# A change to a kernel

A Trainium2 kernel in raw Bass. Each change is traced through the code before it is run; then its result is given, and at the end why.

## The inputs

From the reference program:

~~~python
kernel_name = 'mk_pixart_resid_d1_seqx_r4_3f8715'
~~~

The reference program's inputs, by name, type and shape:

~~~text
x: float32 [16, 128, 256]
ctx_1024: float32 [16, 128, 256]
condB_tau: float32 [16]
fside_BxS2_0: float32 [16, 128]
L0_xcond_Wq: float32 [256, 256]
L0_xcond_bq: float32 [256]
L0_xcond_Wk: float32 [256, 256]
L0_xcond_bk: float32 [256]
L0_xcond_Wv: float32 [256, 256]
L0_xcond_bv: float32 [256]
L0_xcond_Wo: float32 [256, 256]
L0_xcond_bo: float32 [256]
L0_ffn_W1: float32 [8, 256, 1024]
L0_ffn_b1: float32 [8, 1024]
L0_ffn_W2: float32 [8, 1024, 256]
L0_ffn_b2: float32 [8, 256]
L0_ffn_Wr: float32 [256, 8]
L0_ffn_br: float32 [8]
~~~

## The kernel

This version passes the check below. Parts that the changes do not touch are left out, as marked.

~~~python
import concourse.bass as bass
from concourse import mybir
from contextlib import ExitStack
P = 128
B, S, D = 16, 128, 256
KT = D // P
H, DK = 16, 16
E, F = 8, 1024
FC = F // P
T = B * S
G = B // 2
SMALL = 4
TW = 2 * P
NT = (2 * T - E) // TW + E
NS = 2 * NT
EPS = 1e-5
fp32 = mybir.dt.float32
fp16 = mybir.dt.float16
i32 = mybir.dt.int32
ALU = mybir.AluOpType
ACT = mybir.ActivationFunctionType
AX = mybir.AxisListType
def known(t):
    return isinstance(t, int)
def moe_block_kernel(nc, x, ctx_in, tau, side, Wq, bq, Wk, bk, Wv, bv, Wo, bo,
                     W1, b1, W2, b2, Wr, br, out):
    stack = ExitStack()
    with stack:
        def sb(name, shape, dt=fp32):
            return stack.enter_context(nc.sbuf_tensor(name, shape, dt))
        def sem(name):
            return stack.enter_context(nc.semaphore(name))
        q_dram = nc.dram_tensor("q_dram", (2, H // 4, 2, 3, DK, 4 * S), fp16, kind="Internal").ap()
        k_dram = nc.dram_tensor("k_dram", (2, H // 4, 2, 3, DK, 4 * S), fp16, kind="Internal").ap()
        delta_dram = nc.dram_tensor("delta_dram", (2, B, S), fp16, kind="Internal").ap()
        rows_dram = nc.dram_tensor("rows_dram", (2, E + 4, D), fp16, kind="Internal").ap()
        xn2_dram = nc.dram_tensor("xn2_dram", (T + P, D), fp32, kind="Internal").ap()
# ... lines 38 to 74 left out
        QK = sb("QK", [P, 2, 2, H // 2, 2 * S], fp16)
        V = sb("V", [P, 2, 2, 2, H, DK + 1], fp16)
        PT = sb("PT", [P, 3 * 1024])
# ... lines 78 to 92 left out
        QS, KS = QK[:, 0, :, :, :], QK[:, 1, :, :, :]
# ... lines 94 to 100 left out
        PH, PL = [PT[:, r * 1024:(r + 1) * 1024].bitcast(fp16).rearrange("p (h n) -> p h n", n=S) for r in (1, 2)]
# ... lines 102 to 128 left out
        banks = [stack.enter_context(nc.psum_tensor(f"bank{i}", [P, 512], fp32)) for i in range(8)]
        psS, psST, pA, pB = banks[0:2], banks[2:4], banks[4], banks[5]
        pT6 = banks[6][:, 0:256].rearrange("p (k n) -> p k n", k=KT)
        pY6 = banks[6][:, 256:512]
# ... lines 133 to 155 left out
        def wait(eng, name, n):
            if not known(n) or n > 0:
                eng.wait_ge(s[name] if isinstance(name, str) else name, n)
        def own_wait(eng, name, n):
            if known(n):
                eng.wait_ge(s[name], n)
            else:
                n = eng.to_reg(n)
                eng.wait_ge(s["const_ready"], 1)
                eng.wait_ge(s[name], n)
        def chain(eng, name, base=0):
            k = [0]
            def link(ins):
                k[0] += 1
                ins.then_inc(s[name], 1)
                eng.wait_ge(s[name], base + k[0])
            return link
        def attention_steps(eng, step):
            for t in range(3):
                step(t, t % 2)
            with eng.Fori(1, 3) as i:
                step(i * 2 + 1, 1)
                step(i * 2 + 2, 0)
            for t in range(G - 1, G + 2):
                step(t, t % 2)
        def batch_in(t, bb, late):
            return not known(t) or 0 <= 2 * t - 2 + bb - late < B
        def expert_steps(eng, step):
            for t in range(4):
                step(t, t % 2)
            with eng.Fori(2, (NT - 2) // 2) as i:
                step(i * 2, 0)
                step(i * 2 + 1, 1)
            for t in range((NT - 2) // 2 * 2, NT + 2):
                step(t, t % 2)
        def has(t, lo, hi):
            return not known(t) or lo <= t < hi
        ROWS = 3 * DK + 2
        def head_of(place):
            u, j = place // 4, 4 * (place // 8) + place % 4
            return 8 * (j % 2) + 2 * (j // 2) + u % 2
        @block.sync
        def _(sp):
            def load_x(g):
                wait(sp, "xn_ready", g)
                own_wait(sp, "xb_ready", g)
                sp.dma_start(xin[:, :, :], x[bass.ds(g * 2, 2), :, :].rearrange("b s d -> s b d"))\
                  .then_inc(x_loaded, 16)
            def load_ctx(g):
                own_wait(sp, "cT_ps", g)
                sp.dma_start(cin[:, :, :], ctx_in[bass.ds(g * 2, 2), :, :].rearrange("b s d -> s b d"))\
                  .then_inc(c_loaded, 16)
            def load_w(e, n):
                wait(sp, "w_lo", 4 * e + n - 1)
                if n < 2:
                    src = W1[bass.ds(e, 1), n * P:(n + 1) * P, :].rearrange("e p n -> p (e n)")
                    dst = stage[:, n % 2, :]
                else:
                    src = W2[bass.ds(e, 1), (n - 2) * 512:(n - 1) * 512, :]\
                        .rearrange("e (c p) d -> p (e c) d", p=P)
                    dst = stage[:, n % 2, :].rearrange("p (c d) -> p c d", d=D)
                sp.dma_start(dst, src).then_inc(w_loaded[n % 2], 16)
            def rows(v):
                return v.rearrange("(a n) -> a n", a=1)
# ... lines 220 to 253 left out
            def put_x1(b, bb):
                sp.wait_ge(s["x1_ready"], b + 1)
                sp.dma_start(out[bass.ds(b * S, S), :], x1[:, bb, :]).then_inc(x1_stored[bb], 16)
            def put_xn2(b, bb):
                sp.wait_ge(s["xn2_ready"], b + 1)
                sp.dma_start(xn2_dram[bass.ds(b * S, S), :], xn2[:, bb, :]).then_inc(xn2_stored[bb], 16)
            def store_parts(dram, p, parts, name):
                for r, n in enumerate(parts):
                    sp.dma_start(dram[p, :, :, r].rearrange("j a i n -> (j a) i n"),
                                 qkc[:, n, :, :].rearrange("p k n -> p (k n)")).then_inc(s[name], 16)
            def load_stacks(dst, dram, p):
                for par in range(2):
                    sp.dma_start(dst[64 * par:64 * par + 3 * DK, p, :, :].rearrange("p (j c) n -> p j (c n)", c=2),
                                 dram[p, :, par].rearrange("j r i n -> (r i) j n")).then_inc(stack_ready[p], 16)
            def load_deltas(t, p):
                wait(sp, "st_ps", 8 * (t - 1))
                for par in range(2):
                    r = 64 * par + 3 * DK
                    src = delta_dram[:, bass.ds(t * 2, 2), :].rearrange("r b n -> r (b n)")
                    sp.dma_start(KS[r:r + 2, p, :, :],
                                 src.unsqueeze(1).to_broadcast([2, H // 2, 2 * S]))\
                      .then_inc(stack_ready[p], 16)
# ... lines 276 to 316 left out
            def rstd_1(g):
                link = chain(pool, "c_rs1", g)
                own_wait(pool, "ln1_stats", g + 1)
                link(pool.tensor_scalar(rs1[:, 0, :], mv1[:, :, 1], EPS, None, ALU.add))
                pool.tensor_tensor(rs1[:, 1, :], rs1[:, 0, :], nhalf[:, :], ALU.pow).then_inc(s["rstd1"], 1)
# ... lines 322 to 342 left out
            def iota(dst, pattern, base, mult):
                return pool.iota(dst, pattern, base=base, channel_multiplier=mult,
                                 allow_small_or_imprecise_dtypes=True)
# ... lines 346 to 351 left out
            def piece_lo(e, n):
                h, l = ((w1h, w1l), (w2h, w2l))[n // 2]
                at = bass.ds(e * (KT * F) + (n % 2) * 1024, 1024)
                own_wait(pool, "w_hi", 4 * e + n + 1)
                pool.tensor_tensor(l[:, at], stage[:, n % 2, :], h[:, at], ALU.subtract).then_inc(s["w_lo"], 1)
            def x_plus_bo(g, p):
                pool.wait_ge(x_loaded, 16 * (g + 1))
                wait(pool, "x1_ready", 2 * g - 2)
                pool.tensor_tensor(xb[:, p, :, :], xin[:, :, :],
                                   bob[:, :].unsqueeze(1).to_broadcast([P, 2, D]), ALU.add)\
                    .then_inc(s["xb_ready"], 1)
            def exp_lo(b, u):
                pool.wait_ge(s["exp_done"], 4 * b + u + 1)
                pool.tensor_tensor(PL[:, 4 * u:4 * u + 4, :].rearrange("p h n -> p (h n)"), P32[:, u % 2, :],
                                   PH[:, 4 * u:4 * u + 4, :].rearrange("p h n -> p (h n)"), ALU.subtract)\
                    .then_inc(pl_ready[u], 1)
            def rstd_2(b):
                link = chain(pool, "c_rs2", b)
                own_wait(pool, "ln2_stats", b + 1)
                link(pool.tensor_scalar(rs2[:, 0:1], mv2[:, 1:2], EPS, None, ALU.add))
                pool.tensor_tensor(rs2[:, 1:2], rs2[:, 0:1], nhalf[:, 0:1], ALU.pow).then_inc(s["rstd2"], 1)
# ... lines 373 to 396 left out
            def gather(j, p):
                wait(pool, "gT_ps", j - 1)
                pool.tensor_copy(idxg[:, 2 * p:2 * p + 2], slot_rows[:, bass.ds(j * 2, 2)]).then_inc(s["idxg_ready"], 1)
                own_wait(pool, "idxg_ready", j + 1)
                for i in range(2):
                    pool.indirect_dma_start(out=xs[p][:, i, :], out_offset=None, in_=xn2_dram,
                                            in_offset=bass.IndirectOffsetOnAxis(ap=idxg[:, 2 * p + i:2 * p + i + 1], axis=0))\
                        .then_inc(rows_in[p], 16)
            def scatter(j, p):
                pool.wait_ge(s["yy_ready"], j + 1)
                wait(pool, "added", 32 * j)
                pool.tensor_copy(idxs, slot_rows[:, bass.ds(j * 2, 2)]).then_inc(s["idxs_ready"], 1)
                own_wait(pool, "idxs_ready", j + 1)
                for i in range(2):
                    if i:
                        own_wait(pool, "added", 32 * j + 16)
                    pool.indirect_dma_start(out=out, out_offset=bass.IndirectOffsetOnAxis(ap=idxs[:, i:i + 1], axis=0),
                                            in_=yw[p][:, i, :], in_offset=None, compute_op=ALU.add)\
                        .then_inc(s["added"], 16)
            gather(0, 0)
            gather(1, 1)
            def step(t, p):
                if has(t, 0, NT - 2):
                    gather(t + 2, p)
                if has(t, 2, NT + 2):
                    scatter(t - 2, p)
# ... lines 423 to 425 left out
        def _(act):
            def copy(dst, src):
                return act.activation(dst, src, ACT.Copy)
# ... lines 429 to 433 left out
            def piece_hi(e, n):
                at = bass.ds(e * (KT * F) + (n % 2) * 1024, 1024)
                act.wait_ge(w_loaded[n % 2], 32 * e + 16 * (n // 2 + 1))
                copy((w1h, w2h)[n // 2][:, at], stage[:, n % 2, :]).then_inc(s["w_hi"], 1)
            def x_hi(g):
                act.wait_ge(s["xT_ps"], g + 1)
                copy(xT[:, 0, :, :], pA[:, :].rearrange("p (k n) -> p k n", k=KT)).then_inc(s["xh_ready"], 1)
            def ctx_hi(g):
                act.wait_ge(s["cT_ps"], g + 1)
                copy(xT[:, 2, :, :], pB[:, :].rearrange("p (k n) -> p k n", k=KT)).then_inc(s["ch_ready"], 1)
            def qk_hi(g, n, ps, name):
                act.wait_ge(s[name + "_ps"], g + 1)
                wait(act, name + "_stored", 48 * g)
                copy(qkc[:, n, :, :], ps[:, :].rearrange("p (k n) -> p k n", k=KT)).then_inc(s[name + "h_ready"], 1)
            def v_hi(g, p):
                act.wait_ge(s["v_ps"], g + 1)
                wait(act, "po_ps", 2 * (g - 1))
                copy(V[:, 0, p, :, :, 0:DK], pA[:, :].rearrange("p (b h d) -> p b h d", b=2, d=DK))\
                    .then_inc(s["vh_ready"], 1)
            def exps(b, u):
                if u == 0:
                    wait(act, "po_ps", b)
                wait(act, pl_ready[(u + 2) % 4], b + u // 2)
                act.wait_ge(s["st_ps"], 4 * b + u + 1)
                act.activation(P32[:, u % 2, :], psST[u % 2][:, :], ACT.Exp)
                act.activation(PH[:, 4 * u:4 * u + 4, :], psST[u % 2][:, :].rearrange("p (h n) -> p h n", h=4), ACT.Exp)\
                    .then_inc(s["exp_done"], 1)
            def oT_hi(b):
                act.wait_ge(s["oT_ps"], b + 1)
                copy(oT[:, 0, :, :], pT6).then_inc(s["oh_ready"], 1)
            def xn2_T(b):
                act.wait_ge(s["x2T_ps"], b + 1)
                copy(xn2T[:, :, :], pT6).then_inc(s["x2T_ready"], 1)
# ... lines 467 to 520 left out
        def _(dve):
# ... lines 522 to 526 left out
            def ln_1_stats(g):
                dve.wait_ge(x_loaded, 16 * (g + 1))
                for i in range(2):
                    ins = dve.bn_stats(st1[:, i, :], xin[:, i, :])
                ins.then_inc(s["c_ln1"], 1)
                own_wait(dve, "c_ln1", 2 * g + 1)
                for i in range(2):
                    ins = dve.bn_aggr(mv1[:, i, :], st1[:, i, :])
                ins.then_inc(s["ln1_stats"], 1)
            def ln_1(g):
                dve.wait_ge(s["rstd1"], g + 1)
                dve.tensor_tensor(rs1[:, 2, :], rs1[:, 1, :], tau4[:, bass.ds(g * 2, 2)], ALU.mult)\
                    .then_inc(s["c_ln1"], 1)
                dve.wait_ge(s["c_ln1"], 2 * g + 2)
                wait(dve, "xT_ps", g)
                for i in range(2):
                    ins = dve.tensor_scalar(xn[:, i, :], xin[:, i, :], mv1[:, i, 0:1], rs1[:, 2, i:i + 1],
                                            ALU.subtract, ALU.mult)
                ins.then_inc(s["xn_ready"], 1)
            def k2(v):
                return v.rearrange("p (k n) -> p k n", k=KT)
# ... lines 548 to 567 left out
            def x_lo(g):
                dve.wait_ge(s["xh_ready"], g + 1)
                dve.tensor_tensor(xT[:, 1, :, :], k2(pA[:, :]), xT[:, 0, :, :], ALU.subtract)\
                    .then_inc(s["xl_ready"], 1)
            def ctx_lo(g):
                dve.wait_ge(s["ch_ready"], g + 1)
                dve.tensor_tensor(xT[:, 3, :, :], k2(pB[:, :]), xT[:, 2, :, :], ALU.subtract)\
                    .then_inc(s["cl_ready"], 1)
            def qk_lo(g, n, ps, name):
                dve.wait_ge(s[name + "h_ready"], g + 1)
                dve.tensor_tensor(qkc[:, n + 1, :, :], k2(ps[:, :]), qkc[:, n, :, :], ALU.subtract)\
                    .then_inc(s[name + "l_ready"], 1)
            def v_lo(g, p):
                dve.wait_ge(s["vh_ready"], g + 1)
                dve.tensor_tensor(V[:, 1, p, :, :, 0:DK], pA[:, :].rearrange("p (b h d) -> p b h d", b=2, d=DK),
                                  V[:, 0, p, :, :, 0:DK], ALU.subtract).then_inc(s["vl_ready"], 1)
            def maxima(b, u):
                dve.wait_ge(s["s_ps"], 4 * b + u + 1)
                dve.reduce_max(mx[:, 4 * u:4 * u + 4], psS[u % 2][:, :].rearrange("p (h n) -> p h n", h=4),
                               AX.X).then_inc(s["m_red"], 1)
            def maxima_out(b):
                dve.wait_ge(s["m_red"], 4 * b + 4)
                wait(dve, "mT_ps", b)
                dve.tensor_scalar(mm[:, 0:H], mx[:, :], -1.0, None, ALU.mult).then_inc(s["c_mm"], 1)
                dve.wait_ge(s["c_mm"], b + 1)
                dve.scalar_tensor_tensor(out=mm[:, H:2 * H], in0=mx[:, :], scalar=-1.0, in1=mm[:, 0:H],
                                         op0=ALU.mult, op1=ALU.subtract).then_inc(s["mm_ready"], 1)
            def exp_lo(b, u):
                dve.wait_ge(s["exp_done"], 4 * b + u + 1)
                dve.tensor_tensor(PL[:, 4 * u:4 * u + 4, :].rearrange("p h n -> p (h n)"), P32[:, u % 2, :],
                                  PH[:, 4 * u:4 * u + 4, :].rearrange("p h n -> p (h n)"), ALU.subtract)\
                    .then_inc(pl_ready[u], 1)
            def heads_out(b):
                dve.wait_ge(s["po_ps"], b + 1)
                dve.reciprocal(rec[:, :], pO[:, :, DK]).then_inc(s["c_on"], 1)
                dve.wait_ge(s["c_on"], b + 1)
                wait(dve, "oT_ps", b)
                dve.tensor_tensor(on[:, :, :], pO[:, :, 0:DK], rec[:, :].unsqueeze(2).to_broadcast([P, H, DK]),
                                  ALU.mult).then_inc(s["on_ready"], 1)
            def oT_lo(b):
                dve.wait_ge(s["oh_ready"], b + 1)
                dve.tensor_tensor(oT[:, 1, :, :], pT6, oT[:, 0, :, :], ALU.subtract).then_inc(s["ol_ready"], 1)
            def residual(b, bb, p):
                dve.wait_ge(s["y_ps"], b + 1)
                wait(dve, x1_stored[bb], 8 * (b - bb))
                dve.tensor_tensor(x1[:, bb, :], pY6, xb[:, p, bb, :], ALU.add).then_inc(s["x1_ready"], 1)
                dve.wait_ge(s["x1_ready"], b + 1)
                dve.bn_stats(st2[:, :], x1[:, bb, :]).then_inc(s["c_ln2"], 1)
                own_wait(dve, "c_ln2", b + 1)
                dve.bn_aggr(mv2[:, :], st2[:, :]).then_inc(s["ln2_stats"], 1)
            def ln_2(b, bb):
                dve.wait_ge(s["rstd2"], b + 1)
                wait(dve, xn2_stored[bb], 8 * (b - bb))
                dve.tensor_scalar(xn2[:, bb, :], x1[:, bb, :], mv2[:, 0:1], rs2[:, 1:2],
                                  ALU.subtract, ALU.mult).then_inc(s["xn2_ready"], 1)
            def score(b):
                dve.wait_ge(s["r_ps"], b + 1)
                dve.tensor_tensor(sc[:, :, bass.ds(b, 1)], pR.unsqueeze(2), brb[:, :].unsqueeze(2), ALU.add)\
                    .then_inc(s["sc_ready"], 1)
# ... lines 627 to 673 left out
            def over_experts(v):
                return v.rearrange("p e b -> p b e")
            def per_batch(v):
                return v.unsqueeze(1).to_broadcast([P, E, B])
# ... lines 678 to 701 left out
                                   vals[:, 1, :].rearrange("p (c b) -> p c b", c=2), ALU.subtract))
            ranks, counts = pA[:, 0:P], pA[:, P:2 * P]
            flat = [ra[:, i, :, :].rearrange("p e b -> p (e b)") for i in range(3)]
            dve.wait_ge(s["rank_ps"], 1)
            link(dve.tensor_tensor_scan(flat[0], notfirst[:, :], counts, 0.0, ALU.mult, ALU.add))
            link(dve.tensor_tensor(ra[:, 1, :, :], ra[:, 0, :, B - 1:B].to_broadcast([P, E, B]),
                                   steps[:, :].unsqueeze(1).to_broadcast([P, E, B]), ALU.is_gt))
            link(dve.reduce_sum(rc[:, 0, :], ra[:, 1, :, :], AX.X))
            link(dve.tensor_tensor_scan(rc[:, 1, :], onesh[:, 0:E], rc[:, 0, :], 0.0, ALU.mult, ALU.add))
            link(dve.tensor_tensor(rc[:, 2, :], rc[:, 1, :], rc[:, 0, :], ALU.subtract))
            link(dve.tensor_tensor(flat[0], flat[0], counts, ALU.subtract))
            link(dve.tensor_tensor(flat[0], flat[0], ranks, ALU.add))
            link(dve.scalar_tensor_tensor(out=ra[:, 2, :, :], in0=rc[:, 2, :].unsqueeze(2).to_broadcast([P, E, B]),
                                          scalar=float(TW), in1=ra[:, 0, :, :], op0=ALU.mult, op1=ALU.add))
            for k in range(2):
                link(dve.tensor_tensor(ra[:, k, :, :], hot[:, k, :, :], ra[:, 2, :, :], ALU.mult))
                link(dve.reduce_sum(pos[:, k, :], over_experts(ra[:, k, :, :]), AX.X))
            link(dve.tensor_copy(posi[:, 0, :], pos[:, :, :].rearrange("p c b -> p (c b)")))
            link(dve.tensor_scalar(posi[:, 1, :], posi[:, 0, :], 7, None, ALU.arith_shift_right))
            link(dve.tensor_scalar(posi[:, 2, :], posi[:, 0, :], P - 1, None, ALU.bitwise_and))
            link(dve.tensor_copy(posf[:, :, :], posi[:, 1:3, :]))
            link(dve.tensor_tensor(hot_tile, tile_no[:, :].unsqueeze(1).to_broadcast([P, 2 * B, NS]),
                                   posf[:, 0, :].unsqueeze(2).to_broadcast([P, 2 * B, NS]), ALU.is_equal))
            for v in range(3):
                dve.tensor_tensor(hot_val[:, :, v, :], hot_tile,
                                  vals[:, v, :].unsqueeze(2).to_broadcast([P, 2 * B, NS]), ALU.mult)
            dve.tensor_tensor(hot_slot, slot_no[:, :].unsqueeze(1).to_broadcast([P, 2 * B, P]),
                              posf[:, 1, :].unsqueeze(2).to_broadcast([P, 2 * B, P]), ALU.is_equal)\
                .then_inc(s["hot_ready"], 1)
            link(dve.tensor_tensor(tile_e, rc[0:1, 1, :].unsqueeze(1).to_broadcast([1, NT, E]),
                                   tile_no[0:1, 0:NT].unsqueeze(2).to_broadcast([1, NT, E]), ALU.is_le))
            link(dve.reduce_sum(tile_f, tile_e, AX.X))
            link(dve.tensor_scalar(tile_exp, tile_f, float(E - 1), None, ALU.min))
            dve.wait_ge(s["slot_ps"], 1)
            link(dve.tensor_copy(slot_t[:, :, :], pB[:, 0:2 * NS].rearrange("p (a j) -> p a j", a=2)))
            link(dve.tensor_tensor(slot_w, slot_t[:, 1, :], pB[:, 2 * NS:3 * NS], ALU.add))
            link(dve.tensor_scalar(slot_t[:, 1, :], slot_t[:, 0, :], 0.0, part_no[:, 0:1], ALU.is_equal, ALU.mult))
            dve.scalar_tensor_tensor(out=slot_rows[:, :], in0=slot_t[:, 0, :], scalar=float(T),
                                     in1=slot_t[:, 1, :], op0=ALU.add, op1=ALU.add).then_inc(s["routed"], 1)
            def step(t, p):
                if has(t, 0, NT):
                    dve.wait_ge(s["gh_ready"], t + 1)
                    dve.tensor_tensor(xT[:, 2 * p + 1, :, :], k2((pA, pB)[p][:, :]), xT[:, 2 * p, :, :],
                                      ALU.subtract).then_inc(s["gl_ready"], 1)
                if has(t, 1, NT + 1):
                    j, q = t - 1, 1 - p
                    wait(dve, "yy_ps", j - 1)
                    for u in range(4):
                        dve.wait_ge(s["gelu_done"], 4 * j + u + 1)
                        parts = [v[q][:, 2 * u:2 * u + 2, :].rearrange("p c n -> p (c n)") for v in (hh, hl)]
                        dve.tensor_copy(parts[0], hid[u]).then_inc(s["hh_done"], 1)
                        own_wait(dve, "hh_done", 4 * j + u + 1)
                        dve.tensor_tensor(parts[1], hid[u], parts[0], ALU.subtract).then_inc(s["hl_done"], 1)
                if has(t, 2, NT + 2):
                    j = t - 2
                    dve.wait_ge(s["yy_ps"], j + 1)
                    wait(dve, "added", 32 * (j - 1))
                    for i in range(2):
                        ins = dve.tensor_scalar(yw[p][:, i, :], banks[6 + p][:, i * D:(i + 1) * D],
                                                slot_w[:, bass.ds(j * 2 + i, 1)], None, ALU.mult)
                    ins.then_inc(s["yy_ready"], 1)
            expert_steps(dve, step)
        @block.tensor
        def _(pe):
            def split_product(ps, lhs, rhs, first=True, last=True):
                for k in range(KT):
                    for i, (a, b_) in enumerate(((0, 0), (0, 1), (1, 0))):
                        ins = pe.matmul(ps, lhs(a, k), rhs(b_, k), start=first and k == 0 and i == 0,
                                        stop=last and k == KT - 1 and i == 2)
                return ins
            wa = (wah, wal)
            pe.wait_ge(s["ident_ready"], 1)
            pe.wait_ge(s["wa_loaded"], 64)
            for n in range(4):
                for k in range(KT):
                    for a in range(2):
                        ins = pe.transpose(banks[n][:, k * D + a * P:k * D + (a + 1) * P],
                                           stage[:, n // 2, (n % 2) * 512 + a * D + k * P:(n % 2) * 512 + a * D + (k + 1) * P], ident[:, :])
                ins.then_inc(s["wT_ps"], 1)
            pe.wait_ge(s["bcols_loaded"], 16)
            pe.transpose(pA[:, 0:E * FC], bias_rows[0:E * FC, :], ident[0:E * FC, 0:E * FC]).then_inc(s["bc_ps"], 1)
            def turn_x(g):
                pe.wait_ge(s["xn_ready"], g + 1)
                wait(pe, "vl_ready", g)
                if known(g) and g == 0:
                    pe.wait_ge(s["bc_ready"], 1)
                for k in range(KT):
                    for i in range(2):
                        ins = pe.transpose(pA[:, (2 * k + i) * P:(2 * k + i + 1) * P],
                                           xn[:, i, k * P:(k + 1) * P], ident[:, :])
                ins.then_inc(s["xT_ps"], 1)
            def turn_ctx(g):
                pe.wait_ge(c_loaded, 16 * (g + 1))
                wait(pe, "kl_ready", g)
                for k in range(KT):
                    for i in range(2):
                        ins = pe.transpose(pB[:, (2 * k + i) * P:(2 * k + i + 1) * P],
                                           cin[:, i, k * P:(k + 1) * P], ident[:, :])
                ins.then_inc(s["cT_ps"], 1)
            def project_q(g):
                pe.wait_ge(s["xl_ready"], g + 1)
                for c in range(KT):
                    o = pA[:, c * 2 * S:(c + 1) * 2 * S]
                    split_product(o, lambda a, k: wa[a][:, 0, k, c * P:(c + 1) * P],
                                  lambda a, k: xT[:, a, k, :], last=False)
                    if known(g) and g == 0:
                        pe.wait_ge(s["tau_ready"], 1)
                    ins = pe.matmul(o, qrow[:, c * P:(c + 1) * P],
                                    trow[:, bass.ds(g * 2, 2)].unsqueeze(2).to_broadcast([3, 2, S]),
                                    start=False, stop=True)
                ins.then_inc(s["q_ps"], 1)
            def project_k(g):
                pe.wait_ge(s["cl_ready"], g + 1)
                for c in range(KT):
                    o = pB[:, c * 2 * S:(c + 1) * 2 * S]
                    split_product(o, lambda a, k: wa[a][:, 1, k, c * P:(c + 1) * P],
                                  lambda a, k: xT[:, 2 + a, k, :], last=False)
                    ins = pe.matmul(o, kvrow[:, 0, c * P:(c + 1) * P], onesh[0:2, 0:1].to_broadcast([2, 2 * S]),
                                    start=False, stop=True)
                ins.then_inc(s["k_ps"], 1)
            def project_v(g, i):
                if i == 0:
                    pe.wait_ge(s["ql_ready"], g + 1)
                o = pA[:, i * D:(i + 1) * D]
                split_product(o, lambda a, k: xT[:, 2 + a, k, i * S:(i + 1) * S],
                              lambda a, k: wa[a][:, 2, k, :], last=False)
                ins = pe.matmul(o, onesh[0:2, :], kvrow[:, 1, :], start=False, stop=True)
                if i == 1:
                    ins.then_inc(s["v_ps"], 1)
            def scores(b, bb, p, u, keys_first):
                r = 64 * (u % 2)
                ps = (psST if keys_first else psS)[u % 2]
                wait(pe, "exp_done" if keys_first else "m_red", 4 * b + u - 1)
                for i in range(4):
                    j = 4 * (u // 2) + i
                    q = QS[r:r + ROWS, p, j, bb * S:(bb + 1) * S]
                    k = KS[r:r + ROWS, p, j, bb * S:(bb + 1) * S]
                    o = ps[:, i * S:(i + 1) * S]
                    if keys_first:
                        pe.matmul(o, k, q, start=True, stop=False)
                        ins = pe.matmul(o, sel[:, 4 * u + i:4 * u + i + 1].to_broadcast([2 * H, S]), mT[:, :],
                                        start=False, stop=True)
                    else:
                        ins = pe.matmul(o, q, k, start=True, stop=True)
                ins.then_inc(s["st_ps" if keys_first else "s_ps"], 1)
            def values(b, bb, p, u):
                if u == 0:
                    wait(pe, "on_ready", b)
                pe.wait_ge(pl_ready[u], b + 1)
                for k in range(4 * u, 4 * u + 4):
                    h = head_of(k)
                    for w, r in ((PH, 0), (PH, 1), (PL, 0)):
                        ins = pe.matmul(pO[:, h, :], w[:, k, :], V[:, r, p, bb, h, :],
                                        start=(w is PH and r == 0), stop=(w is PL))
                if u == 3:
                    ins.then_inc(s["po_ps"], 1)
            def turn_heads(b):
                pe.wait_ge(s["on_ready"], b + 1)
                wait(pe, "sc_ready", b - 1)
                for k in range(KT):
                    ins = pe.transpose(pT6[:, k, :], on[:, :, :].rearrange("p h d -> p (h d)")[:, k * P:(k + 1) * P],
                                       ident[:, :])
                ins.then_inc(s["oT_ps"], 1)
            def out_product(b):
                pe.wait_ge(s["ol_ready"], b + 1)
                split_product(pY6, lambda a, k: oT[:, a, k, :], lambda a, k: wa[a][:, 3, k, :])\
                    .then_inc(s["y_ps"], 1)
            def turn_xn2(b, bb):
                pe.wait_ge(s["xn2_ready"], b + 1)
                wait(pe, "x1_ready", b + 2 if not known(b) else min(b + 2, B))
                for k in range(KT):
                    ins = pe.transpose(pT6[:, k, :], xn2[:, bb, k * P:(k + 1) * P], ident[:, :])
                ins.then_inc(s["x2T_ps"], 1)
            def route(b):
                pe.wait_ge(s["x2T_ready"], b + 1)
                for k in range(KT):
                    ins = pe.matmul(pR, xn2T[:, k, :], wr[:, k, :], start=(k == 0), stop=(k == KT - 1))
                ins.then_inc(s["r_ps"], 1)
            pe.wait_ge(s["small_in"], 16 * SMALL)
            pe.wait_ge(s["const_ready"], 1)
            pe.wait_ge(s["wT_lo"], 4)
            def stay_warm(ps, n):
                for _ in range(n):
                    pe.matmul(ps[:, :], identh[:, :], wah[:, 0, :, :].rearrange("p k n -> p (k n)"),
                              start=True, stop=True)
            def step(t, p):
                q = 1 - p
                for bb in range(2):
                    b = 2 * t - 2 + bb
                    new, att, ahead = has(t, 0, G), batch_in(t, bb, 0), batch_in(t, bb, -1)
                    r = q if bb == 0 else p
                    if att:
                        pe.wait_ge(s["mm_ready"], b + 1)
                        pe.transpose(pM[0:2 * H, :], mm[:, :], identh[:, :]).then_inc(s["mT_ps"], 1)
                    if new:
                        if bb == 0:
                            turn_x(t)
                        else:
                            project_v(t, 0)
                    if att:
                        stay_warm(psS[0], 0)
                        pe.wait_ge(s["mT_ready"], b + 1)
                        scores(b, bb, q, 0, True)
                    if bb == 0 and new:
                        turn_ctx(t)
                    if batch_in(t, bb, 1):
                        values(b - 1, 1 - bb, p if bb == 0 else q, 3)
                    if bb == 0 and new:
                        project_q(t)
                    if att:
                        scores(b, bb, q, 1, True)
                    if batch_in(t, bb, 1):
                        turn_heads(b - 1)
                    if new:
                        if bb == 0:
                            project_k(t)
                        else:
                            project_v(t, 1)
                    if ahead:
                        if bb == 1:
                            pe.wait_ge(stack_ready[p], 6 * 8 * (t - p) + 6 * 16)
                        scores(b + 1, 1 - bb, r, 0, False)
                    if att:
                        scores(b, bb, q, 2, True)
                        if bb == 0:
                            pe.wait_ge(s["vl_ready"], t)
                        values(b, bb, q, 0)
                    if ahead:
                        scores(b + 1, 1 - bb, r, 1, False)
                    if batch_in(t, bb, 1):
                        out_product(b - 1)
                    if att:
                        values(b, bb, q, 1)
                        scores(b, bb, q, 3, True)
                    if ahead:
                        scores(b + 1, 1 - bb, r, 2, False)
                        if att:
                            stay_warm(psST[0], 0)
                        scores(b + 1, 1 - bb, r, 3, False)
                    if batch_in(t, bb, 2):
                        turn_xn2(b - 2, bb)
                    if att:
                        values(b, bb, q, 2)
                    if batch_in(t, bb, 2):
                        if ahead:
                            stay_warm(psST[0], 0)
                        route(b - 2)
                    if ahead:
                        stay_warm(psST[0], 0)
            attention_steps(pe, step)
            pe.wait_ge(s["mask_ready"], 1)
            pe.matmul(pA[:, 0:P], trih[:, :], mask[:, :], start=True, stop=True)
            pe.matmul(pA[:, P:2 * P], onesh[:, :], mask[:, :], start=True, stop=True).then_inc(s["rank_ps"], 1)
            pe.wait_ge(s["hot_ready"], 1)
            for i in range(2 * B):
                ins = pe.matmul(pB[:, 0:3 * NS], hot_slot[:, i, :],
                                hot_val[:, i, :, :].rearrange("p v j -> p (v j)"),
                                start=(i == 0), stop=(i == 2 * B - 1))
            ins.then_inc(s["slot_ps"], 1)
            pe.wait_ge(s["w_lo"], 4 * E)
            pe.wait_ge(s["b2_moved"], 16)
            pe.wait_ge(s["routed"], 1)
            def step(t, p):
                q = 1 - p
                if has(t, 1, NT + 1):
                    e1 = pe.value_load(tile_exp[0:1, bass.ds(t - 1, 1)], min_val=0, max_val=E - 1)
                if has(t, 2, NT + 2):
                    e2 = pe.value_load(tile_exp[0:1, bass.ds(t - 2, 1)], min_val=0, max_val=E - 1)
                if has(t, 0, NT):
                    pe.wait_ge(rows_in[p], 16 * (t - p) + 32)
                    wait(pe, "gl_ready", t - 1)
                    for k in range(KT):
                        for i in range(2):
                            ins = pe.transpose((pA, pB)[p][:, (2 * k + i) * P:(2 * k + i + 1) * P],
                                               xs[p][:, i, k * P:(k + 1) * P], ident[:, :])
                    ins.then_inc(s["gT_ps"], 1)
                if has(t, 1, NT + 1):
                    j = t - 1
                    pe.wait_ge(s["gl_ready"], j + 1)
                    for u in range(4):
                        wait(pe, "gelu_done", 4 * j + u - 3)
                        for c in range(2):
                            at = (2 * u + c) * P
                            ins = split_product(banks[u][:, c * TW:(c + 1) * TW],
                                                lambda a, k: (w1h, w1l)[a][:, bass.ds(e1 * (KT * F) + k * F + at, P)],
                                                lambda a, k: xT[:, 2 * q + a, k, :])
                        ins.then_inc(s["h_ps"], 1)
                if has(t, 2, NT + 2):
                    j = t - 2
                    pe.wait_ge(s["hl_done"], 4 * j + 4)
                    wait(pe, "yy_ready", j - 1)
                    for i in range(2):
                        ps = banks[6 + p][:, i * D:(i + 1) * D]
                        pe.matmul(ps, onesh[0:2, :], b2r[:, bass.ds(e2 * D, D)], start=True, stop=False)
                        for c in range(FC):
                            for a, b_ in ((0, 0), (0, 1), (1, 0)):
                                ins = pe.matmul(ps, (hh, hl)[a][p][:, c, i * P:(i + 1) * P],
                                                (w2h, w2l)[b_][:, bass.ds(e2 * (FC * D) + c * D, D)],
                                                start=False, stop=(c == FC - 1 and a == 1))
                    ins.then_inc(s["yy_ps"], 1)
            expert_steps(pe, step)
_INS = ['x', 'ctx_1024', 'condB_tau', 'fside_BxS2_0', 'L0_xcond_Wq', 'L0_xcond_bq', 'L0_xcond_Wk', 'L0_xcond_bk',
        'L0_xcond_Wv', 'L0_xcond_bv', 'L0_xcond_Wo', 'L0_xcond_bo', 'L0_ffn_W1', 'L0_ffn_b1', 'L0_ffn_W2',
        'L0_ffn_b2', 'L0_ffn_Wr', 'L0_ffn_br']
def kernel(**inputs):
    import numpy as _np
    import concourse.bacc as _bacc
    from concourse import mybir as _mybir
    from concourse.bass_utils import run_bass_kernel_spmd as _run
    nc = _bacc.Bacc("TRN2", target_bir_lowering=False, num_devices=1)
    arrays, args = {}, []
    for name in _INS:
        a = _np.ascontiguousarray(inputs[name])
        arrays[f"in_{name}_dram"] = a
        args.append(nc.dram_tensor(f"in_{name}_dram", a.shape, _mybir.dt.from_np(a.dtype), kind="ExternalInput").ap())
    args.append(nc.dram_tensor("out_dram", (T + P, D), _mybir.dt.float32, kind="ExternalOutput").ap())
    moe_block_kernel(nc, *args)
    r = _run(nc, [arrays], core_ids=[0])
    return r.results[0]["out_dram"][0:T].reshape(B, S, D)
~~~

## The check

Each version is built for the chip and then run in the instruction-level simulator with its race detector on. The run must end, and the outputs must be finite and agree with the reference within bounds. A version can fail by a data race, a semaphore race, a deadlock, NaN or inf, wrong values, a read of memory that it has not written, or a refusal by the build. The simulator fills memory that was never written with NaN and refuses most reads of bytes that still belong to an earlier tile.

## Change 1, to the kernel above

~~~diff
--- before.py
+++ after.py
@@ -899,7 +899,7 @@
                         else:
                             project_v(t, 0)
                     if att:
-                        stay_warm(psS[0], 0)
+                        stay_warm(psS[0], 1)
                         pe.wait_ge(s["mT_ready"], b + 1)
                         scores(b, bb, q, 0, True)
                     if bb == 0 and new:
@@ -936,7 +936,7 @@
                     if ahead:
                         scores(b + 1, 1 - bb, r, 2, False)
                         if att:
-                            stay_warm(psST[0], 0)
+                            stay_warm(psST[0], 1)
                         scores(b + 1, 1 - bb, r, 3, False)
                     if batch_in(t, bb, 2):
                         turn_xn2(b - 2, bb)
@@ -944,10 +944,10 @@
                         values(b, bb, q, 2)
                     if batch_in(t, bb, 2):
                         if ahead:
-                            stay_warm(psST[0], 0)
+                            stay_warm(psST[0], 2)
                         route(b - 2)
                     if ahead:
-                        stay_warm(psST[0], 0)
+                        stay_warm(psST[0], 2)
             attention_steps(pe, step)
             pe.wait_ge(s["mask_ready"], 1)
             pe.matmul(pA[:, 0:P], trih[:, :], mask[:, :], start=True, stop=True)
~~~

### Trace

1. The diff, in order.
 - First site: `stay_warm(psS[0], 0)` becomes 1. One matmul writes all 512 fp32 columns of bank 0, before `scores(b, bb, q, 0, True)`.
 - Second site: `stay_warm(psST[0], 0)` becomes 1. One matmul writes bank 2, between `scores(b + 1, ..., 2, False)` and `scores(b + 1, ..., 3, False)`.
 - Third site: 0 becomes 2, on bank 2, before `route(b - 2)`.
 - Fourth site: 0 becomes 2, on bank 2, at the end of the half step.
 - All read `identh` and `wah[:, 0, :, :]`. No semaphore is added.

2. Operands. The moving view has KT*D = 512 columns and the output is 512 fp32 = 2 KiB, exactly one bank. `wah` is used by `project_q` as the fp16 high weight. PE waits `wT_lo` 4 and `const_ready` before `attention_steps`, and `identh` already serves the `mm` transpose. Both are used by the passing code at this phase, after those waits. Shape and size are legal.

3. First site: could bank 0 still be read by `maxima`? At b=4 it last held `scores(4, u=2, False)`. PE has just done `pe.wait_ge(s["mm_ready"], b + 1)`, that is 5. On DVE, `maxima_out(4)` waits `m_red` >= 20, so all four maxima of batch 4 are finished before `mm_ready` reaches 5. The next user, `scores(5, ..., 0, False)`, is on PE and opens with start=True; PE matmuls complete in program order. That wait closes the site.

4. Second site: who reads bank 2 last? `psST = banks[2:4]`, so u=0 and u=2 of the keys-first scores use bank 2. With b=4, PE order before the site is:
 - `scores(4, ..., 2, True)` writes bank 2 and raises `st_ps` to 19;
 - `values(4, ..., 0)` waits `pl_ready[0]` >= 5;
 - `scores(5, ..., 1, False)` waits `m_red` >= 20;
 - `values(4, ..., 1)` waits `pl_ready[1]` >= 5;
 - `scores(4, ..., 3, True)` waits `exp_done` >= 16+3-1 = 18;
 - `scores(5, ..., 2, False)` waits `m_red` >= 20+2-1 = 21;
 - the new matmul into bank 2.

5. Is the reader finished there? ACT `exps(4, 2)` waits `st_ps` >= 19, reads `psST[0][:, :]` twice (into `P32` and `PH`), then raises `exp_done` to 19. PE has waited only for 18, which covers u=0 and u=1. `pl_ready[1]` >= 5 also says only that u=1 was exponentiated. The wait that covers u=2 is `pl_ready[2]` >= 5 in `values(4, ..., 2)`, which follows the new matmul.

6. Could `m_red` >= 21 carry the order instead? That needs `maxima(5, 0)` on DVE, whose own wait is `s_ps` >= 21, raised by PE before `scores(4, 2, True)`. It would help only if DVE waited for `exp_done` 19 earlier in its queue. The DVE attention step and the split of `exp_lo` are left out; no printed line gives this order.

7. First and last trips. At t=1, bb=0, b=0: `exp_done` is waited to 2 while `exps(0, 2)` gives 3; same gap. In the loop, t=3 gives b=4 and b=5, as above. The last firing is b=14, since `ahead` needs b+1 < 16: waited 58, needed 59. At b=-1 `att` is false, so the site is skipped.

8. Consequence. A PE write to bank 2 and an ACT read of the same bank overlap, with all quadrants touched. The Trainium skill's PSUM page says that such a pair is not arbitrated and raises a collision. If the write wins, `exps` takes weight data in place of scores, but the unordered pair comes first.

9. Third and fourth sites. Both follow `values(b, bb, q, 2)` when `att` holds, which waits `pl_ready[2]` >= b+1; either `exp_lo` raises that after `exp_done` 4b+3, hence after both reads. The next `scores(b+1, ..., 0, True)` starts bank 2 afresh. At t=0, bb=1 nothing has been written for exponentials yet. These sites are sound, and waits are unchanged, so no hang arises.

10. Weighing. Sites one, three and four are covered by printed waits. Site two overwrites bank 2 one count of `exp_done` too early; only an unseen DVE order could cover it. The forecast is a data race on bank 2, first possible at b=0, with wrong values as the lesser alternative.

Verdict before the run: it fails with a data race (chance of passing: 22 in 100).

### Result

The version failed with a data race.

~~~text
PsumBankConflict: PSUM bank conflict (core 0): PE WRITE(bank2) and the earlier Activation READ(bank2) both use PSUM bank 2, partitions 0-31, and nothing orders them: the earlier instruction is Activation instruction #26 and engine PE is only synchronized with Activation instructions through #23.
Prior Instruction I-1088 : ACT Activation out=[dt.float16@PT_set+3072:[[6144, 128], [1, 512]]] in=[dt.float32@bank2_set:[[512, 128], [1, 512]], 0, 1, 0] func=ActivationFunctionType.Exp  update:S[exp_done]++1
Current Instruction I-3647 :  PE Matmult out=[dt.float32@bank2_set:[[512, 128], [1, 512]]] in=[dt.float16@wah_set:[[2048, 128], [1, 512]], dt.float16@identh_set:[[128, 128], [1, 128]]] start_tensor_calc=True stop_tensor_calc=True tile_size=(128, 128) tile_position=(0, 0) 
~~~

## Trying a fix

Steps 4 and 5 found it: "PE WRITE(bank2)" is the second site's `stay_warm(psST[0], 1)`, and "Activation READ(bank2)", #26, is the `PH` exponential of `exps(b, 2)`. PE's waits cover Activation only through #23. A repair needs a bank whose last readers PE already awaits: `psST[1]`, right after `values(b, bb, q, 1)`.

~~~diff
--- before.py
+++ after.py
@@ -933,9 +933,9 @@
                     if att:
                         values(b, bb, q, 1)
+                        if ahead:
+                            stay_warm(psST[1], 1)
                         scores(b, bb, q, 3, True)
                     if ahead:
                         scores(b + 1, 1 - bb, r, 2, False)
-                        if att:
-                            stay_warm(psST[0], 1)
                         scores(b + 1, 1 - bb, r, 3, False)
                     if batch_in(t, bb, 2):
~~~

Before the moved filler, `values(b, bb, q, 1)` waits `pl_ready[1]` >= b + 1, and `exp_lo` raises that only after `exp_done` 4b+2, so both reads of bank 3 by `exps(b, 1)` are over. `scores(b, bb, q, 3, True)` then rewrites all of bank 3 with start=True. No wait is added, so no new deadlock. The remaining risk is a conflict at the other three sites that the first message hid; their printed waits cover them. Chance of passing: 92 in 100.

The patched version passed the check.

The run confirms that the moved filler meets no conflict on bank 3; the patched version was not run on a chip. The patch cures the fault and adds no wait. It gives up the filler's place between `scores` 2 and 3. "A repair needs a bank whose last readers PE already awaits" is too strict: waiting for `exp_done` >= 4b + 3 before the old site would also order the write.

## Why change 1 failed

The rule is the simulator's ordering check on a PSUM bank. The Trainium skill's PSUM page agrees: TensorE writing while ScalarE reads one bank and quadrant mostly corrupts the read. A chip would likely be harmed when the two overlap, or when the write lands first (not run). Before the change the count was 0, and the next write, `scores(b + 1, ..., 0, True)`, waits for `exp_done` 4b + 3.

The trace in hindsight. The forecast was right, by the real cause; steps 4 and 5 decided it. Step 7's 58 against 59 at b = 14 holds when recounted.

Step 4's list is not complete: between `scores(4, ..., 2, True)` and the site PE also waits for `vl_ready` and, in `out_product(3)`, for `ol_ready` >= 4, and both follow ACT copies. Step 6's "only if DVE waited for `exp_done` 19" and step 10's "only an unseen DVE order could cover it" are therefore too narrow, since the order of ACT's queue is left out as well, and a wait that follows a later ACT copy could carry the order too. Step 6 rested on DVE lines that are left out; the message settles both doubts for the pair it names, since it finds PE not ordered after that read.

The patched version keeps sites one, three and four as changed, which bears out steps 3 and 9 in the simulator only. Step 8's overlap and wrong values in `exps` were not observed; the message shows only that nothing orders the pair. No second fault showed.

To carry over. When a write is added to a rotating PSUM bank, find that bank's last reader on another engine and check that a wait already passed, on the count this reader raises or on one raised after it (as `pl_ready[2]` is at sites three and four), orders the write after the read; a wait that covers only the other bank of the pair does not.
